# A change to a kernel

A Trainium2 kernel in raw Bass. Each change is traced through the code before it is run; then its result is given, and at the end why.

## The inputs

From the reference program:

~~~python
kernel_name = 'mk_perceiver_d4_seqx_r8_a4b21f'
~~~

The reference program's inputs, by name, type and shape:

~~~text
x: float32 [32, 64, 256]
ctx_1024: float32 [32, 128, 128]
mask_BxS2_bf1: bool [32, 128]
L0_xattn_Wq: float32 [256, 2048]
L0_xattn_Wk: float32 [128, 1024]
L0_xattn_Wv: float32 [128, 1024]
L0_xattn_Wo: float32 [2048, 256]
L0_attn_W_in: float32 [256, 256]
L0_attn_b_in: float32 [256]
L0_attn_W_gate: float32 [256, 256]
L0_attn_b_gate: float32 [256]
L0_attn_forget_lambda: float32 [256]
L0_ffn_wg: float32 [8, 256]
L0_ffn_gate_w: float32 [8, 256, 512]
L0_ffn_up_w: float32 [8, 256, 512]
L0_ffn_down_w: float32 [8, 512, 256]
L0_ffn_shared_gate_w: float32 [256, 512]
L0_ffn_shared_up_w: float32 [256, 512]
L0_ffn_shared_down_w: float32 [512, 256]
L1_xattn_Wq: float32 [256, 256]
L1_xattn_bq: float32 [256]
L1_xattn_Wk: float32 [128, 256]
L1_xattn_bk: float32 [256]
L1_xattn_Wv: float32 [128, 256]
L1_xattn_bv: float32 [256]
L1_xattn_Wkv_dca: float32 [128, 512]
L1_xattn_bkv_dca: float32 [512]
L1_xattn_qn_w: float32 [16]
L1_xattn_qn_b: float32 [16]
L1_xattn_kn_w: float32 [16]
L1_xattn_kn_b: float32 [16]
L1_xattn_kn_dca_w: float32 [16]
L1_xattn_kn_dca_b: float32 [16]
L1_xattn_Wo: float32 [256, 256]
L1_xattn_bo: float32 [256]
L1_attn_Wq: float32 [256, 256]
L1_attn_bq: float32 [256]
L1_attn_Wk: float32 [64, 256]
L1_attn_bk: float32 [64]
L1_attn_Wv: float32 [64, 256]
L1_attn_bv: float32 [64]
L1_attn_Wo: float32 [256, 256]
L1_attn_bo: float32 [256]
L1_ffn_W_r: float32 [8, 256]
L1_ffn_b_r: float32 [8]
L1_ffn_W1: float32 [1024, 256]
L1_ffn_b1: float32 [1024]
L1_ffn_W2: float32 [256, 1024]
L1_ffn_b2: float32 [256]
L1_ffn_A1: float32 [8, 8, 256]
L1_ffn_B1: float32 [8, 1024, 8]
L1_ffn_A2: float32 [8, 8, 1024]
L1_ffn_B2: float32 [8, 256, 8]
L2_xattn_Wq: float32 [256, 256]
L2_xattn_bq: float32 [256]
L2_xattn_Wk: float32 [128, 256]
L2_xattn_bk: float32 [256]
L2_xattn_Wv: float32 [128, 256]
L2_xattn_bv: float32 [256]
L2_xattn_Wkv_dca: float32 [128, 512]
L2_xattn_bkv_dca: float32 [512]
L2_xattn_qn_w: float32 [16]
L2_xattn_qn_b: float32 [16]
L2_xattn_kn_w: float32 [16]
L2_xattn_kn_b: float32 [16]
L2_xattn_kn_dca_w: float32 [16]
L2_xattn_kn_dca_b: float32 [16]
L2_xattn_Wo: float32 [256, 256]
L2_xattn_bo: float32 [256]
L2_attn_ln_w: float32 [256]
L2_attn_ln_b: float32 [256]
L2_attn_Wk: float32 [256, 256]
L2_attn_Wv: float32 [256, 256]
L2_attn_Wr: float32 [256, 256]
L2_attn_Wo: float32 [256, 256]
L2_attn_mix_k: float32 [256]
L2_attn_mix_v: float32 [256]
L2_attn_mix_r: float32 [256]
L2_attn_time_decay: float32 [256]
L2_attn_current_token_weight: float32 [256]
L2_ffn_w_gating: float32 [2, 256, 1024]
L2_ffn_w_linear: float32 [1024, 256]
L3_xattn_Wq: float32 [256, 256]
L3_xattn_bq: float32 [256]
L3_xattn_Wk: float32 [128, 256]
L3_xattn_bk: float32 [256]
L3_xattn_Wv: float32 [128, 256]
L3_xattn_bv: float32 [256]
L3_xattn_Wkv_dca: float32 [128, 512]
L3_xattn_bkv_dca: float32 [512]
L3_xattn_qn_w: float32 [16]
L3_xattn_qn_b: float32 [16]
L3_xattn_kn_w: float32 [16]
L3_xattn_kn_b: float32 [16]
L3_xattn_kn_dca_w: float32 [16]
L3_xattn_kn_dca_b: float32 [16]
L3_xattn_Wo: float32 [256, 256]
L3_xattn_bo: float32 [256]
L3_attn_W_in: float32 [1024, 256]
L3_attn_conv_w: float32 [512, 4]
L3_attn_conv_b: float32 [512]
L3_attn_W_x: float32 [160, 512]
L3_attn_W_dt: float32 [512, 128]
L3_attn_b_dt: float32 [512]
L3_attn_A_log: float32 [512, 16]
L3_attn_Dp: float32 [512]
L3_attn_W_out: float32 [256, 512]
L3_ffn_W1: float32 [7, 256, 256]
L3_ffn_Wg: float32 [7, 256, 256]
L3_ffn_W2: float32 [7, 256, 256]
L3_ffn_Ws1: float32 [256, 256]
L3_ffn_Wsg: float32 [256, 256]
L3_ffn_Ws2: float32 [256, 256]
L3_ffn_gate_w: float32 [256, 7]
L3_ffn_gate_b: float32 [7]
L3_ffn_biases: float32 [7]
~~~

## The kernel

This version passes the check below. Parts that the changes do not touch are left out, as marked.

~~~python
from contextlib import ExitStack
import numpy as np
import concourse.bass as bass
from concourse import mybir
ALU = mybir.AluOpType
ACT = mybir.ActivationFunctionType
AX = mybir.AxisListType.X
F32 = mybir.dt.float32
BF16 = mybir.dt.bfloat16
U8 = mybir.dt.uint8
I32 = mybir.dt.int32
ts = bass.ts
P = 128
B, S, D = 32, 64, 256
# ... lines 15 to 21 left out
NT = T // P
# ... lines 23 to 31 left out
def bcast(ap, axis, n):
    v = ap.unsqueeze(axis)
    shape = list(v.shape)
    shape[axis] = n
    return v.broadcast_to(shape)
def semaphores(nc, ctx, prefix, names):
    made = {n: nc.alloc_semaphore(prefix + n) for n in names.split()}
    ctx.callback(lambda: (nc.clear_and_free_semaphores(list(made.values())), nc.all_engine_barrier()))
    return made
def sb(k, ctx, name, shape, dt=F32):
    return ctx.enter_context(k.nc.sbuf_tensor(k.prefix + name, shape, dt))
# ... lines 43 to 47 left out
def layer_norm(k, src, dst, prefetch=None):
# ... lines 49 to 51 left out
    k.prefix = f"ln{k.stage}_"
    with ExitStack() as ctx:
        sem = semaphores(nc, ctx, k.prefix, "mean centred square var log rstd normed")
# ... lines 55 to 112 left out
    def __init__(self, k, ctx, sem, src, dst, banks=1, name="ln", own=None):
        self.k, self.src, self.dst, self.banks, self.ring = k, src, dst, banks, dst.shape[2] // CH
        self.sem = {f"ln_{n}": sem[f"{name}_{n}"] for n in self.STEPS.split()}
# ... lines 116 to 156 left out
class Logits:
    SEMS = " raw raw_copied logits"
    def __init__(self, k, ctx, sem, ln, w_r, slots, p_l):
        self.k, self.sem, self.ln, self.w_r, self.slots, self.p_l = k, sem, ln, w_r, slots, p_l
        self.flat = sb(k, ctx, "raw_logits", [P, 2, P])
    def products(self, pe, c):
# ... lines 163 to 170 left out
        mm.then_inc(self.sem["raw"], 1)
    def copied(self, act, c):
        act.wait_ge(self.sem["raw"], c + 1)
        if c >= 2:
            act.wait_ge(self.sem["logits"], c - 1)
        act.copy(self.flat[:, c % 2, :], self.slots[c % len(self.slots)]).then_inc(self.sem["raw_copied"], 1)
    def turned(self, pe, c):
        pe.wait_ge(self.sem["raw_copied"], c + 1)
        pe.transpose(self.p_l[:, ts(c, P)], self.flat[:, c % 2, :], self.k.ident[:, :]).then_inc(self.sem["logits"], 1)
def gated_scan(k):
    nc = k.nc
    RING = 3
    with ExitStack() as ctx:
        k.prefix = "gs_"
        sem = semaphores(nc, ctx, "gs_", "ln1 ln2 lam proj gates sig alpha asq fix logged beta drive gated scanned added" + Norm.SEMS)
# ... lines 186 to 275 left out
        def _(v):
# ... lines 277 to 279 left out
            def square(c):
# ... lines 281 to 283 left out
                v.memset(flat(alpha, c)[:, 0:H2 * CH:S], 0.0).then_inc(sem["fix"], 1)
# ... lines 285 to 315 left out
def cross_attention_wide(k):
    nc = k.nc
    NH, NG = 16, 8
    scale = float(1.0 / np.sqrt(128.0))
    with ExitStack() as ctx:
        k.prefix = "xw_"
# ... lines 322 to 348 left out
        k.prefix = "xp_"
        with ExitStack() as pre:
            sem = semaphores(nc, pre, "xp_", "merged copied")
# ... lines 352 to 358 left out
                        pe.wait_ge(sem["copied"], n - 3)
# ... lines 360 to 374 left out
                                       ACT.Copy, scale=scale).then_inc(sem["copied"], 1)
                    else:
                        act.activation(vo_h[:, 2 * n - 16:2 * n - 14, :].rearrange("p h f -> p (h f)"), p_m[:, n % 4, :],
                                       ACT.Copy).then_inc(sem["copied"], 1)
# ... lines 379 to 383 left out
        k.prefix = "xw_"
        sem = semaphores(nc, ctx, "xw_", "q_proj q_copied scored masked_scores maxed shifted exped summed recip normed turned "
# ... lines 386 to 388 left out
        prob = sb(k, ctx, "prob", [P, 2, NG, S2])
        probT = sb(k, ctx, "probT", [P, 2, NG, S2])
        ctxm = sb(k, ctx, "ctx_masked", [P, 2, 4, DC])
        nmax = sb(k, ctx, "nmax", [P, NG])
# ... lines 393 to 395 left out
        p_s = ps(k, ctx, "p_s", [P, NG, S2])
# ... lines 397 to 406 left out
        def _(pe):
# ... lines 408 to 418 left out
            def project_out(i):
                pe.wait_ge(sem["mixed_read"], 4 * i + 4)
# ... lines 421 to 425 left out
            def score(i, b, first=False):
                n = 2 * i + b
                for half in range(2):
# ... lines 429 to 433 left out
                    mm.then_inc(sem["scored"], 1)
            def mix(i, b, first=False):
                n = 2 * i + b
                pe.wait_ge(sem["masked"], n + 1)
                if not first:
                    pe.wait_ge(sem["mixed_read"], 2 * n)
                pe.wait_ge(sem["turned"], 2 * n + 2)
# ... lines 441 to 445 left out
                mm.then_inc(sem["mixed"], 1)
# ... lines 447 to 464 left out
        def _(act):
            act.preload_act_table(ACT.Exp)
            def copy_q(i, q):
                act.wait_ge(sem["q_proj"], 4 * i + q + 1)
                act.copy(qs[:, 2 * q:2 * q + 2, :, :].rearrange("p g b t -> p (g b t)"), p_q[:, q % 2, :]).then_inc(sem["q_copied"], 1)
            def exponentials(i, b):
                for half in range(2):
                    part = prob[:, b, 4 * half:4 * half + 4, :]
                    act.wait_ge(sem["shifted"], 4 * i + 2 * b + half + 1)
                    act.activation(part, part, ACT.Exp).then_inc(sem["exped"], 1)
            def mixed(i, b):
                act.wait_ge(sem["mixed"], 2 * i + b + 1)
                for h in range(2):
                    act.copy(us[:, h:NH:2, ts(b, S)].rearrange("p g (a t) -> p g a t", a=2),
                             p_u[:, 2 * h:2 * h + 2, 0:NG * QU].rearrange("p a (g t) -> p g a t", t=QU)).then_inc(sem["mixed_read"], 1)
# ... lines 480 to 495 left out
        def _(v):
# ... lines 497 to 500 left out
            def mask_scores(i, b, half):
                n, part = 2 * i + b, slice(4 * half, 4 * half + 4)
                v.wait_ge(sem["scored"], 2 * n + half + 1)
                v.tensor_tensor(prob[:, b, part, :], p_s[:, part, :], bcast(bias[:, ts(n, S2)], 1, 4), ALU.add).then_inc(sem["masked_scores"], 1)
            def shift(i, b, half):
                n, part = 2 * i + b, slice(4 * half, 4 * half + 4)
                v.wait_ge(sem["masked_scores"], 2 * n + half + 1)
                v.tensor_reduce(nmax[:, part], prob[:, b, part, :], AX, ALU.max, negate=True).then_inc(sem["maxed"], 1)
                v.wait_ge(sem["maxed"], 2 * n + half + 1)
                v.tensor_tensor(prob[:, b, part, :], prob[:, b, part, :], bcast(nmax[:, part], 2, S2), ALU.add).then_inc(sem["shifted"], 1)
            def sums(i, b):
                n = 2 * i + b
                for half in range(2):
                    part = slice(4 * half, 4 * half + 4)
                    v.wait_ge(sem["exped"], 2 * n + half + 1)
                    v.tensor_reduce(rsum[:, 0, part], prob[:, b, part, :], AX, ALU.add).then_inc(sem["summed"], 1)
                    v.wait_ge(sem["summed"], 2 * n + half + 1)
                    v.reciprocal(rsum[:, 1, part], rsum[:, 0, part]).then_inc(sem["recip"], 1)
            def turn(i, b, first=False):
                n = 2 * i + b
                for half in range(2):
                    part = slice(4 * half, 4 * half + 4)
                    v.wait_ge(sem["normed"], 2 * n + half + 1)
                    if not first:
                        v.wait_ge(sem["mixed"], n - 1)
                    v.transpose(probT[:, b, part, :].rearrange("p g s -> p (g s)"), prob[:, b, part, :].rearrange("p g s -> p (g s)")).then_inc(sem["turned"], 1)
# ... lines 527 to 551 left out
        def _(g):
            def mask_context(n):
                g.wait_ge(s_x[n % ROUND], 16 * (n // ROUND + 1))
                if n >= 2:
                    g.wait_ge(sem["mixed"], n - 1)
                g.tensor_tensor(ctxm[:, n % 2, :, :], ctxr[:, n % ROUND, :, :], bcast(maskf[:, n, :], 2, DC), ALU.mult).then_inc(sem["masked"], 1)
            mask_context(0)
            for n in range(B):
                for half in range(2):
                    part = slice(4 * half, 4 * half + 4)
                    g.wait_ge(sem["recip"], 2 * n + half + 1)
                    g.tensor_tensor(prob[:, n % 2, part, :], prob[:, n % 2, part, :], bcast(rsum[:, 1, part], 2, S2), ALU.mult).then_inc(sem["normed"], 1)
# ... lines 564 to 579 left out
def sparse_experts(k, layer, E, I, top, biases):
# ... lines 581 to 587 left out
    with ExitStack() as ctx:
        k.prefix = f"{layer}f_"
# ... lines 590 to 594 left out
        before = sb(k, ctx, "before", [P, P])
# ... lines 596 to 624 left out
        def shared_gate_up(pe, sem, p_g, p_u, c, m, first=0):
# ... lines 626 to 632 left out
        def shared_down(pe, sem, p_d, c, first=0):
# ... lines 634 to 649 left out
        def shared_add(v, sem, p_d, c, first=0):
            v.wait_ge(sem["down"], c - first + 1)
            v.tensor_tensor(k.x[:, :, ts(c, CH)], k.x[:, :, ts(c, CH)], p_d[:, :, :], ALU.add).then_inc(sem["added"], 1)
        k.prefix = f"{layer}r_"
        with ExitStack() as pre:
            sem = semaphores(nc, pre, k.prefix, "shifted exped step picked counted based numbered sorted listed lists turned copied reset gated upped silued hidden down added" + Norm.SEMS + Logits.SEMS)
# ... lines 656 to 703 left out
                    sp.wait_ge(sem["copied"], n + 1)
# ... lines 705 to 708 left out
            def _(pe):
# ... lines 710 to 726 left out
                for n in range(NT // 2):
                    if n >= 2:
                        pe.wait_ge(sem["copied"], n - 1)
# ... lines 730 to 732 left out
                    mm.then_inc(sem["turned"], 1)
# ... lines 734 to 749 left out
                        pe.wait_ge(sem["copied"], NT // 2)
# ... lines 751 to 761 left out
            def _(act):
# ... lines 763 to 775 left out
                act.wait_ge(sem["shifted"], 1)
                act.activation(pr[:, :, :], lg[:, :, :], ACT.Exp).then_inc(sem["exped"], 1)
                for n in range(NT // 2):
                    act.wait_ge(sem["turned"], n + 1)
                    act.copy(rows[:, 2 * n:2 * n + 2, :].rearrange("p t d -> p (t d)"), p_d[:, n % 2, :]).then_inc(sem["copied"], 1)
# ... lines 781 to 797 left out
            def _(v):
# ... lines 799 to 803 left out
                def soften():
# ... lines 805 to 810 left out
                    v.tensor_tensor(lg[:, :, :], logits, bcast(small[:, :], 2, E), ALU.add).then_inc(sem["shifted"], 1)
                    v.wait_ge(sem["exped"], 1)
# ... lines 813 to 941 left out
        k.prefix = f"{layer}b_"
# ... lines 943 to 946 left out
        with ExitStack() as mid:
            sem = semaphores(nc, mid, k.prefix, "turned_x x_copied gated upped silued hidden turned_h h_copied down y_copied "
# ... lines 949 to 1035 left out
            def _(act):
                act.preload_act_table(ACT.Silu)
                for b in range(NB + 1):
# ... lines 1039 to 1043 left out
                    if b >= 1:
                        act.wait_ge(sem["turned_h"], b)
                        act.copy(hT[:, (b - 1) % 2, :, :], p_h).then_inc(sem["h_copied"], 1)
# ... lines 1047 to 1072 left out
        k.prefix = f"{layer}c_"
        sem = semaphores(nc, ctx, k.prefix, "scaled combined folded")
# ... lines 1075 to 1115 left out
class PackedNorm:
# ... lines 1117 to 1121 left out
        self.sem = {n: sem[f"pn_{n}"] for n in self.STEPS.split()}
# ... lines 1123 to 1131 left out
    def copied(self, act):
        act.wait_ge(self.sem["mean"], 1)
        act.copy(self.stat[:, 0, :], self.p_stat).then_inc(self.sem["copied"], 1)
    def spread(self, pe, pair):
        pe.wait_ge(self.s_c, 16)
        pe.wait_ge(self.sem["copied"], 1)
# ... lines 1138 to 1152 left out
        pe.wait_ge(self.sem["copied"], 1)
# ... lines 1154 to 1176 left out
def cross_attention_narrow(k, layer):
# ... lines 1178 to 1183 left out
    HALF = 2 * S2
    with ExitStack() as ctx:
        k.prefix = f"{layer}x_"
        sem = semaphores(nc, ctx, k.prefix, "projected_half merged_keys merged merged_bias merged_out copied projected biased squared tallied logged inverse widened scaled ready out_bias "
                                            "zeroed valued v_main v_copied q_spread scored maxed shifted exped summed recip normed "
                                            "turned turned_read mixed mixed_read out_proj added biased_x" + PackedNorm.SEMS)
# ... lines 1190 to 1212 left out
        qx = sb(k, ctx, "qx", [P, 4, H2, 2, S])
        vx = sb(k, ctx, "vx", [P, 2, H2, 8, 2 * HD])
        prob = sb(k, ctx, "prob", [P, 4, 4, H2, S2])
        probT = sb(k, ctx, "probT", [P, H2, 4, 2, S])
        us = sb(k, ctx, "u", [P, 2, H2, P])
        nmax = sb(k, ctx, "nmax", [P, 2, 2, 4, H2])
        rsum = sb(k, ctx, "rsum", [P, 2, 4, 2, 4, H2])
        shifts = [k.vec(L + n) for n in ("qn_b", "kn_b", "kn_dca_b")]
        p_sf = ps(k, ctx, "p_s", [P, 4, CH])
        p_s = p_sf[:, :, 0:HALF].rearrange("p r (o s) -> p r o s", o=H2)
# ... lines 1223 to 1266 left out
        def _(pe):
# ... lines 1268 to 1288 left out
            def turned_before(n):
                if n >= 3:
                    pe.wait_ge(sem["turned_read"], 2 * (n - 2))
# ... lines 1292 to 1296 left out
                    pe.wait_ge(sem["copied"], 1)
                elif i == 1:
                    pe.wait_ge(sem["copied"], 3)
# ... lines 1300 to 1322 left out
                pe.wait_ge(sem["copied"], 4 if i >= 1 else 2)
# ... lines 1324 to 1337 left out
            def score(n):
                pe.wait_ge(sem["q_spread"], n + 1)
                if n % 4 == 0:
                    pe.wait_ge(sem["ready"], unit_of(KN, n // 4) + 1)
                if n >= 1:
                    pe.wait_ge(sem["shifted"], n)
                else:
                    pe.wait_ge(sem["scaled"], EARLY)
                for o in range(H2):
                    for r in range(4):
                        mm = pe.matmul(p_s[:, r, o, :], qx[32 * r:32 * r + 32, n % 4, o, :, :].rearrange("p j t -> p (j t)"),
                                       kk[32 * r:32 * r + 32, o, ts(n, S2)], start=True, stop=True, skip_group_check=True)
                mm.then_inc(sem["scored"], 1)
# ... lines 1351 to 1358 left out
            def turn(n):
# ... lines 1360 to 1362 left out
                for o in range(H2):
                    if n >= 1:
                        pe.wait_ge(sem["turned_read"], 2 * n + o - 1)
                    for r in range(4):
                        mm = pe.transpose(p_t[:, o, r, :], prob[:, n % 4, r, o, :], k.ident[:, :])
                    mm.then_inc(sem["turned"], 1)
            def mix(n):
                pe.wait_ge(sem["v_copied"], n + 1)
                if n >= 1:
                    pe.wait_ge(sem["mixed_read"], n)
                if n >= 2:
                    pe.wait_ge(sem["added"], n // 2)
                for o in range(H2):
                    pe.wait_ge(sem["turned_read"], 2 * n + o + 1)
# ... lines 1377 to 1379 left out
                mm.then_inc(sem["mixed"], 1)
            def project_out(t):
                pe.wait_ge(sem["mixed_read"], 2 * t + 2)
# ... lines 1383 to 1426 left out
            pe.wait_ge(sem["copied"], 3)
# ... lines 1428 to 1445 left out
        def _(act):
# ... lines 1447 to 1491 left out
            def step(n):
                units = at_step(n)
                if within(n, 0, B):
                    act.wait_ge(sem["shifted"], n + 1)
                    act.activation(prob[:, n % 4, :, :, :], prob[:, n % 4, :, :, :], ACT.Exp, scale=0.25).then_inc(sem["exped"], 1)
# ... lines 1497 to 1499 left out
                if within(n, 2, B + 2):
                    m = n - 2
                    act.wait_ge(sem["valued"], m + 1)
                    if m >= 2:
                        act.wait_ge(sem["mixed"], m - 1)
                    act.copy(own(m, slice(0, P)), p_v[:, 0:D].rearrange("p (g j d) -> p g j d", j=2, d=HD)).then_inc(sem["v_main"], 1)
                    act.wait_ge(sem["v_main"], m + 1)
                    act.copy(own(m, slice(0, DCA)), p_v[0:DCA, D:2 * D].rearrange("p (g j d) -> p g j d", j=2, d=HD)).then_inc(sem["v_copied"], 1)
                if within(n, 3, B + 3):
                    m = n - 3
                    act.wait_ge(sem["mixed"], m + 1)
                    if m >= 4:
                        act.wait_ge(sem["out_proj"], m // 2 - 1)
                    act.copy(us[:, m // 2 % 2, :, ts(m % 2, S)], p_o).then_inc(sem["mixed_read"], 1)
# ... lines 1514 to 1516 left out
                if within(n, 2, B + 2):
                    m = n - 2
                    for o in range(H2):
                        act.wait_ge(sem["turned"], 2 * m + o + 1)
                        if m >= 1:
                            act.wait_ge(sem["mixed"], m)
                        act.copy(probT[:, o, :, :, :].rearrange("p r j t -> p (r j t)"), p_t[:, o, :, :].rearrange("p r q -> p (r q)")).then_inc(sem["turned_read"], 1)
# ... lines 1524 to 1529 left out
            act.copy(wkc[:, :, :].rearrange("p a f -> p (a f)"), p_sf[:, 1, :]).then_inc(sem["copied"], 1)
            act.wait_ge(sem["merged_bias"], 1)
            act.copy(bc[:, :, :], p_c).then_inc(sem["copied"], 1)
# ... lines 1533 to 1535 left out
            act.copy(wqc[:, :, :].rearrange("p a f -> p (a f)"), p_sf[:, 0, :]).then_inc(sem["copied"], 1)
# ... lines 1537 to 1543 left out
            act.copy(bo2[:, :, :], p_b).then_inc(sem["copied"], 1)
# ... lines 1545 to 1553 left out
        def _(v):
# ... lines 1555 to 1559 left out
            def step(n):
                if within(n, 0, B):
                    v.wait_ge(sem["scored"], n + 1)
                    for m, (s0, s1) in enumerate(SEG):
                        mx = v.tensor_reduce(nmax[:, n % 2, m, :, :], p_s[:, :, :, s0:s1], AX, ALU.max, negate=True)
                    mx.then_inc(sem["maxed"], 1)
# ... lines 1566 to 1568 left out
                if within(n, 0, B):
                    v.wait_ge(sem["maxed"], n + 1)
                    if n >= 4:
                        v.wait_ge(sem["turned"], 2 * n - 6)
                    for m, (s0, s1) in enumerate(SEG):
                        sub = v.tensor_tensor(prob[:, n % 4, :, :, s0:s1], p_s[:, :, :, s0:s1], bcast(nmax[:, n % 2, m, :, :], 3, s1 - s0), ALU.add)
                    sub.then_inc(sem["shifted"], 1)
                if n < H2:
                    out_bias_of(n)
                if within(n, 1, B + 1):
                    m = n - 1
                    v.wait_ge(sem["exped"], n)
                    for seg, (s0, s1) in enumerate(SEG):
                        total = v.tensor_reduce(rsum[:, 0, m % 4, seg, :, :], prob[:, m % 4, :, :, s0:s1], AX, ALU.add)
                    total.then_inc(sem["summed"], 1)
                    v.wait_ge(sem["summed"], n)
                    v.reciprocal(rsum[:, 1, m % 4, :, :, :], rsum[:, 0, m % 4, :, :, :]).then_inc(sem["recip"], 1)
# ... lines 1586 to 1593 left out
                v.wait_ge(sem["copied"], 2)
# ... lines 1595 to 1616 left out
        def _(g):
# ... lines 1618 to 1629 left out
            def spread_q(n):
                if n % 8 == 0:
                    g.wait_ge(sem["ready"], unit_of(QN, n // 8) + 1)
                if n >= 4:
                    g.wait_ge(sem["scored"], n - 3)
                g.tensor_tensor(qx[:, n % 4, :, :, :], bcast(q[:, :, ts(n, S)], 2, 2), bcast(bcast(k.half_of[:, :], 1, H2), 3, S), ALU.mult).then_inc(sem["q_spread"], 1)
            def step(n):
                if within(n, 1, B + 1):
                    m = n - 1
                    g.wait_ge(sem["recip"], n)
                    for seg, (s0, s1) in enumerate(SEG):
                        scaled = g.tensor_tensor(prob[:, m % 4, :, :, s0:s1], prob[:, m % 4, :, :, s0:s1], bcast(rsum[:, 1, m % 4, seg, :, :], 3, s1 - s0), ALU.mult)
# ... lines 1642 to 1645 left out
                if n + 2 < B:
                    spread_q(n + 2)
            g.wait_ge(sem["copied"], 4)
# ... lines 1649 to 1653 left out
            spread_q(0)
            spread_q(1)
# ... lines 1656 to 1664 left out
def self_attention(k):
# ... lines 1666 to 1670 left out
    with ExitStack() as ctx:
        k.prefix = "sa_"
        wq = sb(k, ctx, "wq", [P, H2, D])
        wk = sb(k, ctx, "wk", [P, H2, D])
        wv = sb(k, ctx, "wv", [P, H2, S])
        wo = sb(k, ctx, "wo", [P, W, D])
        bvb = sb(k, ctx, "bv", [P, S])
# ... lines 1678 to 1689 left out
        k.prefix = "sap_"
        with ExitStack() as pre:
            sem = semaphores(nc, pre, k.prefix, "proj copied valued v_read v_turned zeroed")
# ... lines 1693 to 1695 left out
            p_v = ps(k, pre, "p_v", [P, 2, 2, 4, S])
            block = pre.enter_context(nc.Block())
            @block.tensor
            def _(pe):
                def values(half):
                    for a in range(H2):
                        for j in range(2):
                            mm = pe.matmul(p_vc[ts(j, S), half, :], wv[:, a, :], k.h[:, a, ts(2 * half + j, CH)], start=a == 0, stop=a == H2 - 1, skip_group_check=True)
# ... lines 1704 to 1711 left out
                        pe.wait_ge(sem["copied"], 2 * (c - 1) + n + 1)
# ... lines 1713 to 1719 left out
                for c in range(NCH):
                    project(c, 0, wq)
                    project(c, 1, wk)
                    if c < 2:
                        turn_values(c)
            @block.scalar
            def _(act):
                for half in range(2):
                    act.wait_ge(sem["valued"], half + 1)
                    act.copy(v_cols[:, half, :], p_vc[:, half, :]).then_inc(sem["v_read"], 1)
                with act.Fori(0, NCH) as c:
                    for n, (dst, b) in enumerate(((q, k.vec(L + "bq")), (kk, k.vec(L + "bk")))):
                        act.wait_ge(sem["proj"], 2 * c + n + 1)
                        for o in range(H2):
                            i = act.activation(dst[:, o, ts(c, CH)], p_p[:, n, o, :], ACT.Identity, bias=b[:, o:o + 1])
                        i.then_inc(sem["copied"], 1)
            @block.gpsimd
            def _(g):
                g.memset(vt[:, :, :, :, :], 0.0).then_inc(sem["zeroed"], 1)
                g.wait_ge(sem["zeroed"], 1)
                for b in range(2):
                    g.memset(vt[ts(b, S), :, :, b, W:W + 1], 1.0)
            @block.vector
            def _(v):
                v.wait_ge(sem["zeroed"], 1)
                v.wait_ge(s_w, 128)
                for half in range(2):
                    v.wait_ge(sem["v_turned"], half + 1)
                    for b in range(2):
                        v.tensor_tensor(vt[ts(b, S), ts(half, NT // 2), :, b, 0:W], p_v[ts(b, S), half, :, :, :].rearrange("p c t (n d) -> p (c t) n d", d=W),
# ... lines 1750 to 1761 stand in the diff
            p_m = ps(k, mid, "p_m", [P, 4, P])
            p_o = ps(k, mid, "p_o", [P, 4, 4, 2, WX])
            block = mid.enter_context(nc.Block())
            @block.tensor
            def _(pe):
                def score(i):
# ... lines 1768 to 1773 stand in the diff
                                for r in range(4):
                                    mm = pe.matmul(p_s[:, r, 2 * o + gp, b, :], qx[32 * r:32 * r + 32, i % 2, o, b, 2 * gp:2 * gp + 2, :].rearrange("p g t -> p (g t)"),
                                                   kk[32 * r:32 * r + 32, o, ts(2 * i + b, S)], start=True, stop=True, skip_group_check=True)
                    mm.then_inc(sem["scored"], 1)
                def turn(i):
                    pe.wait_ge(sem["exped"], i + 1)
                    for m in range(4):
                        if 4 * i + m >= 2:
                            pe.wait_ge(sem["turned_read"], 4 * i + m - 1)
                        for r in range(4):
                            mm = pe.transpose(p_t[:, m % 2, r, :], prob[:, i % 2, r, m, :, :].rearrange("p b s -> p (b s)"), k.ident[:, :])
                        mm.then_inc(sem["turned"], 1)
                def mix(i):
                    if i >= 1:
                        pe.wait_ge(sem["mixed_read"], i)
                    for m in range(4):
                        pe.wait_ge(sem["turned_read"], 4 * i + m + 1)
                        for r in range(4):
                            mm = pe.matmul(p_m[32 * r:32 * r + 32, m, :], vt[:, i, 4 * (m // 2) + r, :, :].rearrange("p b d -> p (b d)"), probT[:, m, r, :],
                                           start=True, stop=True, skip_group_check=True)
                    mm.then_inc(sem["mixed"], 1)
                def turn_back(i):
                    pe.wait_ge(sem["mixed_read"], i + 1)
                    if i >= 1:
                        pe.wait_ge(sem["weighed"], i)
                    for m in range(4):
                        mm = pe.transpose(p_o[:, m, :, :, :].rearrange("p r b d -> p (r b d)"), oT[:, m, :], k.ident[:, :])
                    mm.then_inc(sem["returned"], 1)
                warm = p_t[:, 0, :, :].rearrange("p r q -> p (r q)")
                keep_warm(pe, k, warm, 3)
                score(0)
                keep_warm(pe, k, warm, 4)
                for i in range(NT):
                    if i + 1 < NT:
                        score(i + 1)
                    turn(i)
                    if i >= 1:
                        turn_back(i - 1)
                    mix(i)
                turn_back(NT - 1)
# ... lines 1814 to 1840 stand in the diff
                    v.wait_ge(sem["recip"], i + 1)
                    for b in range(2):
                        part = v.tensor_tensor(ox[:, :, i, b, :, :].rearrange("p d m r -> p (m r) d"), p_o[:, :, :, b, 0:W].rearrange("p m r d -> p (m r) d"),
                                               bcast(rsum[:, :, :, b].rearrange("p m r -> p (m r)"), 2, W), ALU.mult)
                    part.then_inc(sem["weighed"], 1)
                soft(0, 0, free=False)
                soft(1, 1, free=False)
                with v.Fori(1, NT // 2) as j:
                    for u in range(2):
                        soft(2 * j + u, u)
                        weigh(2 * j + u - 2)
                weigh(NT - 2)
                weigh(NT - 1)
            @block.gpsimd
            def _(g):
                def spread_q(i, u):
                    for o in range(H2):
# ... lines 1858 to 1869 stand in the diff
        bo = k.vec(L + "bo")
        block = ctx.enter_context(nc.Block())
        @block.tensor
        def _(pe):
            for o in range(H2):
                for d in range(W):
                    for c in range(4):
                        rows = slice(32 * c, 32 * c + 32)
                        mixed = ox[rows, d, :, :, :, :].rearrange("p t b (o g) r -> p (t b o) r g", o=2)
                        mm = pe.matmul(p_y[:, o, c, :], wo[rows, d, ts(o, P)], mixed, start=d == 0, stop=d == W - 1, skip_group_check=True)
                mm.then_inc(sem["out_proj"], 1)
            pe.wait_ge(sem["added"], 1)
            keep_warm(pe, k, p_y[:, 0, 0, :], 3)
        @block.vector
        def _(v):
            for o in range(H2):
                v.wait_ge(sem["out_proj"], o + 1)
                xv = k.x[:, o, :].rearrange("p (n c) -> p c n", c=4)
                v.scalar_tensor_tensor(out=xv, in0=p_y[:, o, :, :], scalar=bo[:, o:o + 1], in1=xv, op0=ALU.add, op1=ALU.add).then_inc(sem["added"], 1)
def lora_moe(k):
    nc = k.nc
    L = "L1_ffn_"
    E, R, F = 8, 8, 1024
    ER, M, ROWS = E * R, F // P, 2 * E + 2
    with ExitStack() as ctx:
        k.prefix = "lm_"
        w_r = sb(k, ctx, "w_r", [P, H2, 32])
        br = sb(k, ctx, "br", [P, E])
        w1 = sb(k, ctx, "w1", [P, H2, F])
        w2 = sb(k, ctx, "w2", [P, M, D])
        a1 = sb(k, ctx, "a1", [P, H2, P])
# ... lines 1901 to 1913 left out
        PART = F8_WIDE // NCH
# ... lines 1915 to 1931 left out
        k.prefix = "lmf_"
        with ExitStack() as pre:
            sem = semaphores(nc, pre, k.prefix, "cleared low low_copied shifted exped step picked turned routed selected weights_read rest_read" + Norm.SEMS + Logits.SEMS)
# ... lines 1935 to 1954 left out
            def _(pe):
# ... lines 1956 to 1959 left out
                def turn(c):
# ... lines 1961 to 1965 left out
                    mm.then_inc(sem["turned"], 1)
# ... lines 1967 to 1987 left out
                lo.turned(pe, 0)
# ... lines 1989 to 1991 left out
                lo.turned(pe, 1)
                lo.products(pe, 2)
                low(2)
                lo.turned(pe, 2)
                lo.products(pe, 3)
                low(3)
                lo.turned(pe, 3)
# ... lines 1999 to 2012 left out
            def _(act):
                def low_copied(c):
                    act.wait_ge(sem["low"], c + 1)
                    act.copy(z[:, ts(c, CH)], p_k[:, c, :]).then_inc(sem["low_copied"], 1)
                def routed(c):
                    act.wait_ge(sem["turned"], c + 1)
                    act.copy(rT[:, ts(c, CH)], p_n[:, c % 2, :]).then_inc(sem["routed"], 1)
                def weights(c):
                    act.wait_ge(sem["selected"], c + 1)
                    act.copy(wb[:, 0, ts(c, CH)], p_k[:, 2, :])
                    act.copy(wb[:, 1, ts(c, CH)], p_k[:, 3, :]).then_inc(sem["weights_read"], 1)
# ... lines 2024 to 2040 left out
                act.wait_ge(sem["shifted"], 1)
                act.activation(pr[:, :, :], lg[:, :, :], ACT.Exp).then_inc(sem["exped"], 1)
# ... lines 2043 to 2051 left out
            def _(v):
# ... lines 2053 to 2068 left out
                chain(v.tensor_reduce(small[:, :], vals[:, :, :], AX, ALU.max, negate=True))
                v.tensor_tensor(lg[:, :, :], vals[:, :, :], bcast(small[:, :], 2, E), ALU.add).then_inc(sem["shifted"], 1)
                v.wait_ge(sem["exped"], 1)
                chain(v.tensor_reduce(small[:, :], pr[:, :, :], AX, ALU.add))
# ... lines 2073 to 2077 left out
                for j in range(2):
                    chain(v.tensor_tensor(big[:, :, :], pr[:, :, :], ohs[:, j, :, :], ALU.mult))
                    chain(v.tensor_reduce(res[:, :, 2 * E + j], big[:, :, :], AX, ALU.add))
# ... lines 2081 to 2087 left out
        k.prefix = "lmm_"
        sem = semaphores(nc, ctx, k.prefix, "first second gelued weighed summed low2 out z2 outer added f8_step")
# ... lines 2090 to 2098 left out
        def _(pe):
# ... lines 2100 to 2103 left out
            for c in range(NCH):
# ... lines 2105 to 2113 left out
                def third(m):
                    for j in range(2):
                        pe.wait_ge(sem["weighed"], 2 * (n + m) + j + 1)
# ... lines 2117 to 2139 left out
        def _(act):
            act.preload_act_table(ACT.Gelu_apprx_tanh)
            act.sem_inc(sem["gelued"], 4)
            with act.Fori(0, NCH) as c:
# ... lines 2144 to 2153 left out
        def _(v):
# ... lines 2155 to 2157 left out
            with v.Fori(0, NCH) as c:
                n = M * c
                for m in range(M):
                    raw = f8_raw[:, ts(c, PART)]
                    if m == 2:
                        v.tensor_scalar(f8_ex[:, :].bitcast(I32), raw.bitcast(I32), 0x7F800000, None, ALU.bitwise_and).then_inc(sem["f8_step"], 1)
                        v.wait_ge(sem["f8_step"], 4 * c + 1)
                        v.tensor_scalar(f8_mg[:, :], f8_ex[:, :], FP8_MIN_NORMAL, FP8_MAGIC, ALU.max, ALU.mult).then_inc(sem["f8_step"], 1)
                    elif m == 4:
                        v.wait_ge(sem["f8_step"], 4 * c + 2)
                        v.tensor_tensor(f8_ex[:, :], raw, f8_mg[:, :], ALU.add).then_inc(sem["f8_step"], 1)
# ... lines 2169 to 2173 left out
                    for j in range(2):
                        v.wait_ge(sem["gelued"], 2 * (n + m) + j + 5)
                        v.tensor_tensor(hh[:, m % 2, j, :], hh[:, m % 2, j, :], wb[:, j, ts(c, CH)], ALU.mult).then_inc(sem["weighed"], 1)
                    v.wait_ge(sem["weighed"], 2 * (n + m) + 2)
# ... lines 2178 to 2183 left out
def time_mixing(k):
    nc = k.nc
    L = "L2_attn_"
    S1 = S + 1
    N = H2 * CH
    with ExitStack() as ctx:
        k.stage += 1
        k.prefix = "tm_"
        sem = semaphores(nc, ctx, k.prefix, "pad affine diff mixed proj kept decay constant joined shifts exps scanned den num "
                                            "values weighed ln_in logged inverse fused out added" + Norm.SEMS + Norm.SEMS2)
# ... lines 2194 to 2198 left out
        mx = sb(k, ctx, "mixed", [P, 3, H2, CH])
# ... lines 2200 to 2219 left out
        def tok(ap):
            return ap.rearrange("p (o b t) -> p (o b) t", o=H2, t=S)
        def keys(c):
            return kp[:, c % 2, :, :, 1:S1].rearrange("p o b t -> p (o b) t")
        prev, now = (mt[:, :, :, n:n + S].rearrange("p o b t -> p (o b) t") for n in range(2))
# ... lines 2225 to 2231 left out
        def _(pe):
            def project(c, n):
                pe.wait_ge(sem["mixed"], 3 * c + n + 1)
# ... lines 2235 to 2278 left out
        def _(act):
            def affine(c):
                act.wait_ge(sem["lm_normed"], c + 1)
                if c >= 2:
                    act.wait_ge(sem["mixed"], 3 * (c - 1))
                for o in range(H2):
                    i = act.activation(yp[:, c % 2, o, :, 1:S1], y0[:, o, ts(c % 2, CH)].rearrange("p (b t) -> p b t", t=S), ACT.Identity,
                                       scale=ln_w[:, o:o + 1], bias=ln_b[:, o:o + 1])
                i.then_inc(sem["affine"], 1)
            def keep(c, n):
                for o in range(H2):
                    act.wait_ge(sem["proj"], H2 * (3 * c + n) + o + 1)
                    if n == 0:
                        i = act.copy(kp[:, c % 2, o, :, 1:S1], p_p[:, o, :].rearrange("p (b t) -> p b t", t=S))
                    elif n == 1:
                        if c >= 2:
                            act.wait_ge(sem["weighed"], 2 * (c - 1))
                        i = act.copy(vv[:, c % 2, o, :], p_p[:, o, :])
# ... lines 2297 to 2358 left out
        def _(v):
            def mix(c):
                v.wait_ge(sem["affine"], c + 1)
                if c >= 2:
                    v.wait_ge(sem["mixed"], 3 * (c - 1))
                v.tensor_tensor(tok(flat(diff[:, c % 2, :, :])), yp[:, c % 2, :, :, 1:S1].rearrange("p o b t -> p (o b) t"),
                                yp[:, c % 2, :, :, 0:S].rearrange("p o b t -> p (o b) t"), ALU.subtract).then_inc(sem["diff"], 1)
                v.wait_ge(sem["diff"], c + 1)
                for n in range(3):
                    if c >= 1:
                        v.wait_ge(sem["proj"], H2 * (3 * (c - 1) + n + 1))
                    for o in range(H2):
                        i = v.scalar_tensor_tensor(out=mx[:, n, o, :].rearrange("p (b t) -> p b t", t=S), in0=diff[:, c % 2, o, :].rearrange("p (b t) -> p b t", t=S),
                                                   scalar=mixes[n][:, o:o + 1], in1=yp[:, c % 2, o, :, 0:S], op0=ALU.mult, op1=ALU.add)
                    i.then_inc(sem["mixed"], 1)
# ... lines 2374 to 2393 left out
            for c in range(NCH):
# ... lines 2395 to 2406 left out
                for o in range(H2):
                    i = v.scalar_tensor_tensor(out=latest[:, ts(o, CH)].rearrange("p (b t) -> p b t", t=S), in0=kp[:, c % 2, o, :, 1:S1], scalar=cur[:, o:o + 1],
                                               in1=mt[:, o, :, 0:S], op0=ALU.add, op1=ALU.max)
# ... lines 2410 to 2417 left out
                v.tensor_tensor(prod[:, 0, :], expo[1], flat(vv[:, c % 2, :, :]), ALU.mult).then_inc(sem["weighed"], 1)
# ... lines 2419 to 2421 left out
                v.wait_ge(sem["weighed"], 2 * c + 1)
# ... lines 2423 to 2425 left out
                v.tensor_tensor(prod[:, 1, :], expo[3], flat(vv[:, c % 2, :, :]), ALU.mult).then_inc(sem["weighed"], 1)
# ... lines 2427 to 2432 left out
                v.wait_ge(sem["weighed"], 2 * c + 2)
# ... lines 2434 to 2448 left out
def gated_fp8(k):
# ... lines 2450 to 2456 left out
    with ExitStack() as ctx:
        k.stage += 1
        k.prefix = "f8_"
        sem = semaphores(nc, ctx, k.prefix, "h_exponent h_magic h_moved h_rounded proj copied gelued product exponent magic moved rounded out unloaded residual" + Norm.SEMS)
# ... lines 2461 to 2470 left out
        mv = sb(k, ctx, "moved", [P, 2, CH])
# ... lines 2472 to 2483 left out
                    pe.wait_ge(sem["copied"], 2 * (m - 1))
# ... lines 2485 to 2516 left out
        def _(act):
# ... lines 2518 to 2527 left out
            for m in range(2 * NP):
# ... lines 2529 to 2534 left out
                act.copy(gb[:, m % 2, :], p_g[:, m % 2, 0, :]).then_inc(sem["copied"], 1)
                act.copy(ub[:, n % 2, m % 2, :], p_g[:, m % 2, 1, :]).then_inc(sem["copied"], 1)
                act.wait_ge(sem["copied"], 2 * m + 1)
                act.activation(ge[:, n % 2, m % 2, :], gb[:, m % 2, :], ACT.Gelu_apprx_tanh).then_inc(sem["gelued"], 1)
        @block.vector
        def _(v):
# ... lines 2541 to 2554 left out
            def round_pair(n):
                v.wait_ge(sem["gelued"], 2 * n + 2)
                v.wait_ge(sem["copied"], 4 * n + 4)
                if n >= 1:
                    v.wait_ge(sem["moved"], n)
# ... lines 2560 to 2568 left out
                v.tensor_tensor(mv[:, :, :], ac[:, :, :], mg[:, :, :], ALU.add).then_inc(sem["moved"], 1)
                v.wait_ge(sem["moved"], n + 1)
# ... lines 2571 to 2601 left out
def state_space(k):
# ... lines 2603 to 2605 left out
    CT = CH // 2
    NC2 = T // CT
    RING, QUARTER = 4, 4
    ROWS, PARTS = BC_ROWS, BC_PARTS
# ... lines 2610 to 2614 left out
    with ExitStack() as ctx:
        k.prefix = "ss_"
# ... lines 2617 to 2632 left out
        rows = nc.dram_tensor("ss_bc_rows", (NC2, 2 * N, CT), F32, kind="Internal").ap()
        s_rows = nc.alloc_semaphore("ss_rows_stored")
        s_bc = [nc.alloc_semaphore(f"ss_bc_loaded{n}") for n in range(N // QUARTER)]
        def load_bc(sp, c, part):
            first, last = PARTS[part], PARTS[part + 1]
            sp.dma_start(bcs[:, first:last, :].rearrange("p r t -> p (r t)"),
                         rows[c, first:last].rearrange("r t -> (r t)").partition_broadcast(P)).then_inc(s_bc[part], 16)
        k.stage += 1
        k.prefix = "ssp_"
        with ExitStack() as pre:
            sem = semaphores(nc, pre, k.prefix, "zeroed xp xp_read tap convolved xc zp z ranked dt_copied bc_copied turned turn_copied stepped "
# ... lines 2644 to 2684 left out
            def _(pe):
# ... lines 2686 to 2723 left out
                def turn(c):
                    pe.wait_ge(sem["bc_copied"], c + 1)
                    pe.transpose(p_b[:, 1, :], bcq[:, c, :], k.ident[:, :]).then_inc(sem["turned"], 1)
# ... lines 2727 to 2752 left out
            def _(act):
# ... lines 2754 to 2769 left out
                def ranks(c):
# ... lines 2771 to 2773 left out
                    act.copy(dt[:, :], p_r[:, :]).then_inc(sem["dt_copied"], 1)
                    act.wait_ge(sem["ranked"], 2 * c + 2)
                    act.copy(bcq[:, c, :], p_b[:, 0, :]).then_inc(sem["bc_copied"], 1)
# ... lines 2777 to 2782 left out
                def turned(c):
                    act.wait_ge(sem["turned"], c + 1)
                    act.copy(bT[:, c, :], p_b[:, 1, :]).then_inc(sem["turn_copied"], 1)
# ... lines 2786 to 2856 left out
        k.prefix = "ssm_"
        sem = semaphores(nc, ctx, k.prefix, "decayed driven_g driven_t input starts scanned weighed_v weighed_g summed gated out added "
                                            "turned turn_copied diagonal")
        RING_W, LAG = 5, 2
        u = sb(k, ctx, "u", [P, 2, E4, CT])
        uT = sb(k, ctx, "uT", [P, 2, 2, CH])
        more = sb(k, ctx, "weighed", [P, RING_W - RING, E4 * CT])
        drive = [k.h[:, a, ts(b, E4 * CT)] for a in range(H2) for b in range(2)]
        weighed = [k.ctxT[:, ts(a, E4 * CT)] for a in range(RING)] + [more[:, a, :] for a in range(RING_W - RING)]
# ... lines 2866 to 2872 left out
        NT_, NG = len(on_tensor), len(on_gpsimd)
# ... lines 2874 to 2898 left out
        def _(pe):
# ... lines 2900 to 2907 left out
            def turn(c, b):
# ... lines 2909 to 2914 left out
                mm.then_inc(sem["turned"], 1)
# ... lines 2916 to 2956 left out
        def _(act):
# ... lines 2958 to 2965 left out
            def turned(c, b):
                i = 2 * c + b
                act.wait_ge(sem["turned"], i + 1)
                if c >= 2:
                    act.wait_ge(sem["driven_t"], NT_ * (c - 1))
                act.copy(uT[:, c % 2, b, :], p_t[:, :]).then_inc(sem["turn_copied"], 1)
# ... lines 2972 to 2997 left out
        def _(g):
            def begin(c):
                if c >= 2:
                    g.wait_ge(sem["turned"], 2 * (c - 1))
# ... lines 3002 to 3025 left out
        def _(v):
# ... lines 3027 to 3032 left out
            for n in range(TOTAL):
# ... lines 3034 to 3042 left out
                if s in on_gpsimd:
                    if n >= RING_W:
                        v.wait_ge(sem["summed"], n - RING_W + 1)
                    v.tensor_tensor_scan(weighed[n % RING_W], factor, term, 0.0, ALU.mult, ALU.add).then_inc(sem["scanned"], 1)
# ... lines 3047 to 3063 left out
    k.prefix = ""
# ... lines 3065 to 3256 left out
~~~

## The check

Each version is built for the chip and then run in the instruction-level simulator with its race detector on. The run must end, and the outputs must be finite and agree with the reference within bounds. A version can fail by a data race, a semaphore race, a deadlock, NaN or inf, wrong values, a read of memory that it has not written, or a refusal by the build. The simulator fills memory that was never written with NaN and refuses most reads of bytes that still belong to an earlier tile. The race detector takes semaphore waits and drains, with what follows from them, as order. Queue order serves between TensorE's matmuls and transposes, except in the row-tile case below; on another engine it does not order a compute instruction's write after an earlier compute instruction's read, whatever the distance. It also counts as data races, when nothing orders them, two engines on one PSUM bank and 32-partition quadrant, reads included; two matmuls from different row tiles of one tiling mode into one bank and quadrant; and two Pool instructions in which different Q7 cores both read or both write the same 16 partitions, the cores being counted from each operand's start partition. A wait on an engine's compute instruction covers its earlier compute instructions. Most reads of SBUF or PSUM bytes last written under another tensor's name are refused, padding included.

## Change 1, to the kernel above

~~~diff
--- before.py
+++ after.py
@@ -1750,12 +1750,13 @@
                                         bcast(bvb[ts(b, S), :].rearrange("p (n d) -> p n d", d=W), 1, NT // 2), ALU.add)
         k.prefix = "sam_"
         with ExitStack() as mid:
-            sem = semaphores(nc, mid, k.prefix, "q_spread scored maxed shifted exped turned turned_read mixed mixed_read returned recip weighed")
+            sem = semaphores(nc, mid, k.prefix, "q_spread scored copied maxed shifted moved exped turned turned_read mixed mixed_read returned recip weighed")
             qx = sb(k, mid, "qx", [P, 2, H2, 2, 4, S])
             prob = sb(k, mid, "prob", [P, 2, 4, 4, 2, S])
+            raw = sb(k, mid, "raw", [P, 4, 2, S])
             probT = sb(k, mid, "probT", [P, 4, 4, P])
             oT = sb(k, mid, "oT", [P, 4, P])
-            nmax = sb(k, mid, "nmax", [P, 4, 8])
+            nmax = sb(k, mid, "nmax", [P, 2, 4, 8])
             rsum = sb(k, mid, "rsum", [P, 4, 4, 2])
             p_s = ps(k, mid, "p_s", [P, 4, 4, 2, S])
             p_t = ps(k, mid, "p_t", [P, 2, 4, P])
@@ -1768,6 +1769,7 @@
                     pe.wait_ge(sem["q_spread"], i + 1)
                     if i >= 1:
                         pe.wait_ge(sem["shifted"], i)
+                        pe.wait_ge(sem["copied"], i)
                     for o in range(H2):
                         for gp in range(2):
                             for b in range(2):
@@ -1814,27 +1816,42 @@
             @block.scalar
             def _(act):
                 act.preload_act_table(ACT.Exp)
-                def tile(i, u):
+                def copy_raw(i, free=True):
+                    act.wait_ge(sem["scored"], i + 1)
+                    if free:
+                        act.wait_ge(sem["moved"], i)
+                    act.copy(raw[:, :, :, :], p_s[:, 3, :, :, :]).then_inc(sem["copied"], 1)
+                def tile(i, u, last=False):
                     act.wait_ge(sem["shifted"], i + 1)
+                    act.wait_ge(sem["moved"], i + 1)
                     act.activation(prob[:, u, :, :, :, :], prob[:, u, :, :, :, :], ACT.Exp, scale=scale).then_inc(sem["exped"], 1)
+                    if not last:
+                        copy_raw(i + 1)
                     for m in range(4):
                         act.wait_ge(sem["turned"], 4 * i + m + 1)
                         act.copy(probT[:, m, :, :], p_t[:, m % 2, :, :]).then_inc(sem["turned_read"], 1)
                     act.wait_ge(sem["mixed"], i + 1)
                     act.copy(oT[:, :, :], p_m[:, :, :]).then_inc(sem["mixed_read"], 1)
-                with act.Fori(0, NT // 2) as j:
+                copy_raw(0, free=False)
+                with act.Fori(0, NT // 2 - 1) as j:
                     for u in range(2):
                         tile(2 * j + u, u)
+                tile(NT - 2, 0)
+                tile(NT - 1, 1, last=True)
             @block.vector
             def _(v):
                 def soft(i, u, free=True):
                     v.wait_ge(sem["scored"], i + 1)
-                    v.tensor_reduce(nmax[:, :, :], p_s[:, :, :, :, :].rearrange("p r m b s -> p r (m b) s"), AX, ALU.max, negate=True).then_inc(sem["maxed"], 1)
+                    if free:
+                        v.wait_ge(sem["moved"], i - 1)
+                    v.tensor_reduce(nmax[:, u, 0:3, :], p_s[:, 0:3, :, :, :].rearrange("p r m b s -> p r (m b) s"), AX, ALU.max, negate=True)
+                    v.wait_ge(sem["copied"], i + 1)
+                    v.tensor_reduce(nmax[:, u, 3, :], raw[:, :, :, :].rearrange("p m b s -> p (m b) s"), AX, ALU.max, negate=True).then_inc(sem["maxed"], 1)
                     v.wait_ge(sem["maxed"], i + 1)
                     if free:
                         v.wait_ge(sem["turned"], 4 * i - 4)
-                    v.tensor_tensor(prob[:, u, :, :, :, :].rearrange("p r m b s -> p (r m b) s"), p_s[:, :, :, :, :].rearrange("p r m b s -> p (r m b) s"),
-                                    bcast(nmax[:, :, :].rearrange("p r m -> p (r m)"), 2, S), ALU.add).then_inc(sem["shifted"], 1)
+                    v.tensor_tensor(prob[:, u, 0:3, :, :, :].rearrange("p r m b s -> p (r m b) s"), p_s[:, 0:3, :, :, :].rearrange("p r m b s -> p (r m b) s"),
+                                    bcast(nmax[:, u, 0:3, :].rearrange("p r m -> p (r m)"), 2, S), ALU.add).then_inc(sem["shifted"], 1)
                 def weigh(i):
                     v.wait_ge(sem["returned"], i + 1)
                     v.reciprocal(rsum[:, :, :, :], p_o[:, :, :, :, W]).then_inc(sem["recip"], 1)
@@ -1858,12 +1875,24 @@
                         last = g.tensor_tensor(qx[:, u, o, :, :, :], bcast(q[:, o, ts(i, P)].rearrange("p (b t) -> p b t", b=2), 2, 4),
                                                bcast(bcast(k.head_of4[:, :], 1, 2), 3, S), ALU.mult)
                     last.then_inc(sem["q_spread"], 1)
+                def move(i, u, free=True):
+                    g.wait_ge(sem["copied"], i + 1)
+                    g.wait_ge(sem["maxed"], i + 1)
+                    if free:
+                        g.wait_ge(sem["turned"], 4 * i - 4)
+                    g.tensor_tensor(prob[:, u, 3, :, :, :].rearrange("p m b s -> p (m b) s"), raw[:, :, :, :].rearrange("p m b s -> p (m b) s"),
+                                    bcast(nmax[:, u, 3, :], 2, S), ALU.add).then_inc(sem["moved"], 1)
                 spread_q(0, 0)
                 spread_q(1, 1)
-                with g.Fori(1, NT // 2) as j:
+                for u in range(2):
+                    move(u, u, free=False)
+                    spread_q(2 + u, u)
+                with g.Fori(1, NT // 2 - 1) as j:
                     for u in range(2):
-                        g.wait_ge(sem["scored"], 2 * j + u - 1)
-                        spread_q(2 * j + u, u)
+                        move(2 * j + u, u)
+                        spread_q(2 * j + u + 2, u)
+                move(NT - 2, 0)
+                move(NT - 1, 1)
         k.prefix = "sao_"
         sem = semaphores(nc, ctx, k.prefix, "out_proj added")
         p_y = ps(k, ctx, "p_y", [P, H2, 4, CH])
~~~

### Trace

1. The hunks, in the diff's order.
   - Semaphores: `copied` and `moved` are new. `raw` [P,4,2,S] is 2 KiB per partition. `nmax` gains a two-slot axis (256 B in place of 128 B).
   - PE `score`: an added wait `copied >= i`.
   - ACT: `copy_raw` moves `p_s[:, 3]` into `raw`. `tile` waits for `moved`, and calls `copy_raw(i + 1)` after the exponential. The loop becomes 7 trips plus two peeled tiles.
   - Vector `soft`: the reduce is split over `p_s[:, 0:3]` and `raw`, `nmax` is indexed by `u`, and the subtraction covers r = 0..2 only. It adds waits on `moved` and `copied`.
   - Pool: `move` subtracts for r = 3. The explicit `scored` wait before `spread_q` is gone. The loop runs j = 1..6 with peels at both ends.

2. Shapes and banks. T is 32 × 64 = 2048, so NT = 16. `p_s[:, r]` is 4·2·64 = 512 fp32, which is 2 KiB, one bank per r. The four PSUM tensors printed are `p_s` (4 banks), `p_t` (2·4·128 fp32, 2 banks), `p_m` (1 bank) and `p_o`; none changes. Vector now reads banks 0..2 of `p_s` and ACT reads bank 3. The helper `ps` is left out, but the row-tile matmuls of the passing code also put each r in its own bank. The split follows that boundary, so ACT's copy and Vector's reduce may overlap.

3. Legality. Pool's `tensor_tensor` takes `prob[:, u, 3]` as [P,8,64], `raw` as [P,8,64] and `bcast(nmax[:, u, 3, :], 2, S)` as [P,8,64]. All three are SBUF, so the rule in the Trainium skill's PSUM page that GpSimd cannot touch PSUM is kept. The copy by ACT is the only way r = 3 leaves PSUM. Vector's views are [P,3,8,64] into [P,3,8], then [P,24,64] with `nmax[:, u, 0:3, :]` flattened to 24. Strides 8 and 1 merge. Each Vector instruction has at most one PSUM tensor input.

4. Trip counts. ACT: `copy_raw(0)`, then tiles 0..13 copy 1..14, `tile(14)` copies 15, and `tile(15, last=True)` copies none. That gives 16 copies. Pool: spreads 0,1, then `move(0)`, spread 2, `move(1)`, spread 3; for i = 2..13 moves and spreads 4..15; then moves 14,15. That gives 16 moves and 16 spreads. Slots: `2*j + u + 2` has the parity of u, so `qx[:, u]` is right. The peeled ACT tiles 14 and 15 use slots 0 and 1, right too.

5. Can `spread_q(2, 0)` overwrite `qx` slot 0 while `score(0)` reads it, now that the `scored` wait is gone? `move(0)` begins with `g.wait_ge(sem["copied"], 1)`, and ACT's `copy_raw(0)` waited for `scored >= 1`, set by the last matmul of `score(0)`. In general `copied >= i+1` implies `scored >= i+1`, and `spread_q(i+2)` follows `move(i)` on the queue behind that wait. The removed wait is thus replaced through ACT.

6. WAR on `p_s`. `score(i)` waits for `shifted >= i`, which covers Vector's reduce and subtraction of i-1 on banks 0..2. It also waits for `pe.wait_ge(sem["copied"], i)`, covering ACT's read of bank 3 for i-1. For i = 0 there is no earlier reader.

7. `raw`. The write of tile i waits for `moved >= i`, so `move(i-1)` has finished reading. Vector's reduce of `raw` for i-1 is a second reader with no direct wait in `copy_raw`. `move(i-1)` itself waited for `maxed >= i`, the increment of exactly that reduce, so the order follows by way of Pool. First reads: Vector waits for `copied >= i+1`, and Pool does the same. No byte is read before its copy.

8. `nmax` within Vector. The first reduce carries no increment, but `v.wait_ge(sem["maxed"], i + 1)` waits on the second reduce and covers it. Could the reduce of tile i overwrite `nmax[:, u, 0:3]` while the subtraction of i-2 still reads it? Queue order does not suffice there. `soft(i)` first waits for `scored >= i+1`, and `score(i)` waited for `shifted >= i`, so subtractions up to i-1 are complete.

9. `nmax[:, u, 3]` across engines. Pool's `move(i-2)` is the earlier reader, and it posts `moved = i-1`. `soft(i)` waits for exactly `i - 1`: i = 2 waits for 1, i = 15 waits for 14. `soft(0)` and `soft(1)` use fresh slots. Pool's read of the current value waits for `maxed >= i+1`.

10. `prob`. Vector writes r = 0..2 and Pool writes r = 3, disjoint bytes. For slot reuse both wait for `turned >= 4*i - 4`, all four turns of i-2 (i = 2: 4, i = 15: 56). Those turns waited for `exped`, which waited for both `shifted` and `moved`, so the older writes and the exponential are behind it. ACT's exponential reads the whole slot after `shifted >= i+1` and `moved >= i+1`.

11. Cycles at the start. `spread_q(0)` and `spread_q(1)` wait on nothing printed in their block. `score(0)` → `copy_raw(0)` → `soft(0)` gives maxed 1, shifted 1 → `move(0)` gives moved 1. `score(1)` needs q_spread 2, shifted 1, copied 1: all present. ACT `tile(0)` exponentiates, then `copy_raw(1)` needs scored 2 and moved 1. PE issued `score(1)` ahead of `turn(0)`, so ACT does not wait on work behind itself.

12. Middle trip, i = 7. PE `score(8)` needs q_spread 9 (`spread_q(8)`, after `move(6)`), shifted 8, copied 8. ACT `tile(7)` waits moved 8; `move(7)` needs turned 24, from `turn(5)`. `copy_raw(8)` needs scored 9, from `score(8)`, before `turn(7)`. PE `turn_back(6)` needs weighed 6, from `weigh(5)` behind `soft(7)`. `soft(7)` needs copied 8, which `tile(6)` posts before its `turned` waits. No wait points back.

13. Last trip. PE i = 15 issues no score. `tile(15)` needs shifted 16 and moved 16. `move(15)` needs copied 16 (from `tile(14)`), maxed 16 and turned 56 (`turn(13)`). `turn(15)`, `turn_back(14)` and `mix(15)` then run, and `turn_back(15)` ends after `weigh(14)`. It terminates.

14. Semaphore races, Pool cores, space. `copied` is raised by ACT alone and `moved` by Pool alone; the prefix `sam_` keeps `copied` apart from the earlier one. Every Pool operand of `move` spans all 128 partitions from 0, so each core keeps its own 16. Growth is about 2.1 KiB; the total cannot be formed from the printed lines.

15. Weighing. Values are unchanged: r = 3 uses its own maximum over the same fp32 data. No fault appeared. The riskiest new access is ACT's rewrite of `raw` against Vector's reduce of it, closed by `g.wait_ge(sem["maxed"], i + 1)` in front of the `moved` increment. The forecast is a pass, with the unprinted space total as the remaining doubt.

Verdict before the run: it passes the check (chance of passing: 90 in 100).

### Result

The version passed the check. It also gave the right result on a Trainium2 chip.

## Why change 1 passed

A near version failed with a data race:

~~~text
PsumBankConflict: PSUM bank conflict (core 0): Activation READ(sam_p_s) and the earlier DVE READ(sam_p_s) both use PSUM bank 3, partitions 0-31, and nothing orders them: the earlier instruction is DVE instruction #951 and engine Activation is only synchronized with DVE instructions through #950.
Prior Instruction I-11591 : DVE TensorReduce wait:S[sam_scored]>=1 out=[dt.float32@sam_nmax_set:[[64, 128], [1, 32]]] in=[dt.float32@sam_p_s_set:[[2048, 128], [64, 32], [1, 64]]] op=AluOpType.max axis=AxisListType.X negate=True  update:S[sam_maxed]++1
[cut]
~~~

From that version to this one:

~~~diff
--- before.py
+++ after.py
@@ -1845,5 +1845,7 @@
                     if free:
                         v.wait_ge(sem["moved"], i - 1)
-                    v.tensor_reduce(nmax[:, u, :, :], p_s[:, :, :, :, :].rearrange("p r m b s -> p r (m b) s"), AX, ALU.max, negate=True).then_inc(sem["maxed"], 1)
+                    v.tensor_reduce(nmax[:, u, 0:3, :], p_s[:, 0:3, :, :, :].rearrange("p r m b s -> p r (m b) s"), AX, ALU.max, negate=True)
+                    v.wait_ge(sem["copied"], i + 1)
+                    v.tensor_reduce(nmax[:, u, 3, :], raw[:, :, :, :].rearrange("p m b s -> p (m b) s"), AX, ALU.max, negate=True).then_inc(sem["maxed"], 1)
                     v.wait_ge(sem["maxed"], i + 1)
                     if free:
~~~

The easiest place to break is PSUM bank 3, which holds `p_s[:, 3]`. ACT's `copy_raw` reads it after only `scored` and, for later tiles, `moved >= i`, which says nothing of Vector's work on tile i. Vector's first reduce starts on the same `scored >= i + 1`, so the two engines may run together.

The near version reduced `p_s[:, :, :, :, :]`, all four banks. Its message names that TensorReduce, with input `[64, 32]` runs of 64 (4 × 8 groups) and wait `sam_scored>=1`, against an Activation READ of `sam_p_s` in bank 3. The Activation is likely the first `copy_raw`; the message prints no id for it.

The passing version reads `p_s[:, 0:3, :, :, :]`, banks 0 to 2, and takes r = 3 from `raw` in SBUF after `v.wait_ge(sem["copied"], i + 1)`. The subtraction is also limited to `0:3`. Vector thus never touches bank 3 in this block. PE's rewrite of it is held by `pe.wait_ge(sem["copied"], i)`.

The deciding rule, from the message and the check's text, is that two engines on one bank and 32-partition quadrant need an order, reads included. The Trainium skill's PSUM page agrees: a ScalarE read with a VectorE read raises the collision error on silicon. The near version on a chip: not run.

The trace in hindsight. The forecast was right. Step 2 decided it: "Vector now reads banks 0..2 of `p_s` and ACT reads bank 3", with `p_s[:, r]` at 4·2·64 = 512 fp32, exactly one 2 KiB bank. Step 7 closes the new read of `raw` by `copied` and its rewrite by `moved` through `maxed`. Step 15 ranked the rewrite of `raw` as riskiest, whereas the near run failed at bank 3, which step 2 had closed.

Recounted: 16 copies, 16 moves, 16 spreads, and `turned` 24 at i = 7 and 56 at i = 15.

Step 14 left the space total open, and step 2 rested on the left-out `ps` helper. The build's success settles the space; the near message, naming bank 3, is consistent with the layout.

To carry over. When part of a PSUM tensor's reading moves to another engine, check that every remaining instruction on the old engine, the reduce as well as the subtraction, leaves that bank or is ordered with the new reader; two reads of one bank and quadrant already conflict.
